# A change to a kernel

A Trainium2 kernel in raw Bass. Each change is traced through the code before it is run; then its result is given, and at the end why.

## The inputs

From the reference program:

~~~python
kernel_name = 'mk_decoder_postln_d1_seqx_r4_99ec3c'
~~~

The reference program's inputs, by name, type and shape:

~~~text
x: float32 [4, 1024, 256]
ctx_768: float32 [4, 64, 192]
mask_BxS2_bf1: bool [4, 64]
L0_attn_norm1_w: float32 [256]
L0_attn_norm2_w: float32 [256]
L0_attn_in_proj_w: float32 [1024, 256]
L0_attn_in_proj_b: float32 [1024]
L0_attn_conv_w: float32 [512, 1, 4]
L0_attn_conv_b: float32 [512]
L0_attn_x_proj_w: float32 [96, 512]
L0_attn_dt_proj_w: float32 [512, 64]
L0_attn_dt_proj_b: float32 [512]
L0_attn_A_log: float32 [512, 16]
L0_attn_D_ssm: float32 [512]
L0_attn_out_proj_w: float32 [256, 512]
L0_attn_out_proj_b: float32 [256]
L0_attn_proj_write_w: float32 [256, 256]
L0_attn_proj_read_w: float32 [256, 256]
L0_attn_decay: float32 []
L0_xattn_Wq: float32 [256, 256]
L0_xattn_Wk: float32 [192, 256]
L0_xattn_Wv: float32 [192, 256]
L0_xattn_Wo: float32 [256, 256]
L0_ffn_Wg: float32 [256, 8]
L0_ffn_bg: float32 [8]
L0_ffn_W1: float32 [8, 256, 1024]
L0_ffn_b1: float32 [8, 1024]
L0_ffn_W2: float32 [8, 1024, 256]
L0_ffn_b2: float32 [8, 256]
L0_ffn_gamma: float32 [256]
L0_ffn_beta: float32 [256]
~~~

## The kernel

This version passes the check below. Parts that the changes do not touch are left out, as marked.

~~~python
from contextlib import ExitStack
import numpy as np
import concourse.bass as bass
from concourse import mybir
ALU = mybir.AluOpType
ACT = mybir.ActivationFunctionType
AX = mybir.AxisListType
F32 = mybir.dt.float32
BF16 = mybir.dt.bfloat16
I32 = mybir.dt.int32
U32 = mybir.dt.uint32
U8 = mybir.dt.uint8
# ... lines 13 to 27 left out
def decoder_layer(nc, x, ctxT, ctx_mask, norm1_w, norm2_w, in_wT, in_b, conv_w, conv_b, xp_wT, dt_wT, dt_b,
# ... lines 29 to 43 left out
    HALF = T // 2
    JT = HALF // P
# ... lines 46 to 73 left out
    with ExitStack() as ctx:
# ... lines 75 to 150 left out
        xd = carve(HALF)
# ... lines 152 to 244 left out
        consts_step = sem("consts_step")
        consts_ready = sem("consts_ready")
        dve_setup = sem("dve_setup")
        act_setup = sem("act_setup")
        squares = sem("squares")
        root = sem("root")
        inverse = sem("inverse")
        inv_std = sem("inv_std")
        normed = sem("normed")
        tap0_ready = sem("tap0_ready")
        conv_step = sem("conv_step")
        xm_ready = sem("xm_ready")
        soft_abs = sem("soft_abs")
        soft_exp = sem("soft_exp")
        soft_log = sem("soft_log")
        small_found = sem("small_found")
        slope_ready = sem("slope_ready")
        cubic_step = sem("cubic_step")
        series_step = sem("series_step")
        gate_ready = sem("gate_ready")
        replaced = sem("replaced")
        dt_ready = sem("dt_ready")
        dtu_ready = sem("dtu_ready")
        b_by_act = sem("b_by_act")
        b_by_pool = sem("b_by_pool")
        da_ready = sem("da_ready")
        dbu_full = sem("dbu_full")
        scanned = sem("scanned")
        c_stored = sem("c_stored")
        c_loaded = [sem(f"c_loaded{q}") for q in range(4)]
        carried = sem("carried")
        c_weighed = sem("c_weighed")
        summed = sem("summed")
        y_kept = sem("y_kept")
        diag_ready = sem("diag_ready")
        xb_ready = sem("xb_ready")
        sum01 = sem("sum01")
        base_ready = sem("base_ready")
        ln_stats = sem("ln_stats")
        ln_done = sem("ln_done")
        blocks_ready = sem("blocks_ready")
        score_max = sem("score_max")
        expo = sem("expo")
        sum_inv = sem("sum_inv")
        route_step = sem("route_step")
        gap_exp = sem("gap_exp")
        routed = sem("routed")
        steps_ready = sem("steps_ready")
        xs_zeroed = sem("xs_zeroed")
        xs_sorted = sem("xs_sorted")
        xs_loaded = sem("xs_loaded")
        w_ready = [sem("w_ready0"), sem("w_ready1")]
        tileT_full = sem("tileT_full")
        tileT_ready = sem("tileT_ready")
        hid_full = sem("hid_full")
        hid_ready = sem("hid_ready")
        gelu_ready = sem("gelu_ready")
        turn_full = sem("turn_full")
        hidT_ready = sem("hidT_ready")
        y_full = sem("y_full")
        y_ready = sem("y_ready")
        y_stored = sem("y_stored")
        picked_in = [sem(f"picked_in{q}") for q in range(B)]
        x2_stored = sem("x2_stored")
        x2_first = sem("x2_first")
        x2_middle = sem("x2_middle")
        eps_ready = sem("eps_ready")
        expert_ready = sem("expert_ready")
        fin_step = sem("fin_step")
        fin_root = sem("fin_root")
        stored = sem("stored")
        waits_passed = sem("waits_passed")
        CONSTS = 10
        CHUNKS = NS * KI
        ITEMS = 8
        GROUPS = B // 2
        RUN = ITEMS * CHUNKS
        TAIL = 60
        DA_SLOTS, H_SLOTS, C_SLOTS = 6, 8, 4
        FILL_BANKS = 2
# ... lines 325 to 346 stand in the diff
        for g0 in range(GROUPS):
            for slot_at in range(-1, ITEMS + 1):
                for r in range(CHUNKS):
                    for name, times, shift, by, later in STAGES:
                        if r in times and 0 <= slot_at + shift < ITEMS:
                            now = (g0 * (ITEMS + 2) + slot_at) * CHUNKS + r
                            assert not drained_by[by] or drained_by[by][-1] <= now + later
                            assert len(bg_jobs) < 2 or bg_jobs[-2][2] <= now + 1
                            drained_by[by].append(now + later)
                            bg_at[name, g0 * ITEMS + slot_at + shift, times.index(r)] = (len(bg_jobs), len(drained_by[by]))
                            bg_jobs.append((by, len(drained_by[by]), now + later))
        def filled(name, i, j):
            return bg_at[name, i, j][0] + 1
        def taken(name, i, j):
            return bg_at[name, i, j][1]
        def bg_bank(name, i, j):
            return FILL_BANKS + bg_at[name, i, j][0] % 2
        def alone(engine):
            engine.sem_inc(waits_passed, 1)
        def chunk(c):
            q, n, f = c // CHUNKS, c % CHUNKS // KI, c % KI
            return q, n, f
        def item_at(p):
            q = p // 2
            return p % 2, q, q // 2, q % 2
        def when(c):
            s, r = divmod(c, CHUNKS)
            items = [q if 0 <= q < ITEMS else None for q in (s - 1, s, s + 1, s + 2)]
            return (r, *items)
        order_d = [("score", 0, 0), ("score", 0, 1), ("score", 1, 0), ("score", 1, 1)]
        order_a = []
        for t in range(TT + 2):
            order_d += [("score", t + 2, n) for n in range(2) if t + 2 < TT]
            order_d += [("out", t - 1, 0)] if 1 <= t <= TT else []
            order_a += [("probs", t, n) for n in range(2) if t < TT]
            order_a += [("heads", t - 2, 0)] if t >= 2 else []
        assert len(order_d) == len(order_a) == 3 * TT
        def score_job(t, n):
            return order_d.index(("score", t, n))
        def out_job(t):
            return order_d.index(("out", t, 0))
        def probs_job(t, n):
            return order_a.index(("probs", t, n))
        def heads_job(t):
            return order_a.index(("heads", t, 0))
        GAP_STEP = NT + 1
        SEL_STEP = GAP_STEP + NT + 4
        FIN_NORM = 3 * TT + 1
        FIN_PER = TT + TT + 2 * FIN_NORM + 3
        batch_order = [0, B - 1] + list(range(1, B - 1))
        turn_order = [(k, 2 * q + half) for q in batch_order for half in range(2) for k in range(KD)]
        assert CH == 2 * B and x2_out.offset == x2[:, NT - TT:NT, :].offset
        block = ctx.enter_context(nc.Block())
        loads = [
            (in_w_sb[:, :, :], in_wT.rearrange("(k p) f -> p k f", p=P)),
            (out_w_sb[:, :, :], out_wT.rearrange("(k p) f -> p k f", p=P)),
            (xp_w_sb[:, :, :], xp_wT.rearrange("(k p) f -> p k f", p=P)),
            (dt_w_sb[:, :], dt_wT),
            (write_w_sb[:, :, :], write_wT.rearrange("(k p) f -> p k f", p=P)),
            (read_w_sb[:, :, :], read_wT.rearrange("(k p) f -> p k f", p=P)),
            (wq_sb[:, :, :], Wq.rearrange("(k p) f -> p k f", p=P)),
            (wo_sb[:, :, :], Wo.rearrange("(k p) f -> p k f", p=P)),
            (norm_sb[:, 0, :], norm1_w),
            (norm_sb[:, 1, :], norm2_w),
            (in_b_sb[:, :], in_b),
            (conv_w_sb[:, :, :], conv_w),
            (conv_b_sb[:, :], conv_b),
            (dt_b_sb[:, :], dt_b),
            (d_sb[:, :], D_ssm),
            (alog_sb[:, :, :], A_log),
            (out_b_sb[:, :], out_b.rearrange("(a n) -> a n", a=1).broadcast_to([P, D])),
            (lng[:, 0:1], decay.rearrange("(a n) -> a n", a=1).broadcast_to([P, 1])),
            (mask_u8[:, :, :], ctx_mask.rearrange("(a b) m -> a b m", a=1)),
            (wk_sb[:, :, :], Wk.rearrange("(c p) f -> p c f", p=CP)),
            (wv_sb[:, :, :], Wv.rearrange("(c p) f -> p c f", p=CP)),
            (wg_sb[:, :, :], Wg.rearrange("(k p) f -> p k f", p=P)),
            (bg_sb[:, :], bg.rearrange("(a n) -> a n", a=1).broadcast_to([P, E])),
            (gamma_sb[:, :], gamma.rearrange("(a n) -> a n", a=1).broadcast_to([P, D])),
            (beta_sb[:, :], beta.rearrange("(a n) -> a n", a=1).broadcast_to([P, D])),
        ] + [(ctx_sb[:, :, b, r * M:(r + 1) * M], ctxT[b].rearrange("(c p) m -> p c m", p=CP))
             for b in range(B) for r in range(2)]
        LOADED = 16 * len(loads)
        ZEROED = 16 * (-(-(TILES + 1) // 4) + (TILES - FEWEST) // 4)
        def load_expert(engine, e, r):
            one = bass.ds(e, 1)
            engine.dma_start(w1_sb[:, r, :, :], W1[one].rearrange("a (k p) f -> p (a k) f", p=P)).then_inc(w_ready[r], 16)
            engine.dma_start(w2_sb[:, r, :, :], W2[one].rearrange("a (k p) f -> p (a k) f", p=P)).then_inc(w_ready[r], 16)
            engine.dma_start(b1_sb[:, r, :], b1[one, :].broadcast_to([P, HID])).then_inc(w_ready[r], 16)
            engine.dma_start(b2_sb[:, r, :], b2[one, :].broadcast_to([P, D])).then_inc(w_ready[r], 16)
        def expert_tiles(engine, e):
            return (engine.value_load(bound[0:1, bass.ds(e, 1)], min_val=0, max_val=TILES - 1),
                    engine.value_load(bound[0:1, bass.ds(e + 1, 1)], min_val=2, max_val=TILES))
        @block.sync
        def _(sp):
            sp.sem_inc(x2_stored, 16)
            for u in range(2):
                sp.dma_start(xin[:, u, :, :], x[u].rearrange("(t p) d -> p t d", p=P)).then_inc(x_loaded[u], 16)
            for dst, src in loads[0::2]:
                sp.dma_start(dst, src).then_inc(w_loaded, 16)
            def keep_x2(b):
                sp.wait_ge(ln_done, b * (2 * TT) + 2 * TT)
                sp.dma_start(x2_dram[bass.ds(b * TT, TT)].rearrange("t p d -> p t d"), x2_out).then_inc(x2_stored, 16)
            sp.wait_ge(consts_ready, 1)
            rows = xs_dram.rearrange("(p r) d -> p (r d)", p=P)
            for c in range(-(-(TILES + 1) // 4)):
                lo, hi = c * 4 * D, min((c + 1) * 4 * D, (TILES + 1) * D)
                sp.dma_start(rows[:, lo:hi], zeros[:, 0:hi - lo]).then_inc(xs_zeroed, 16)
            rows = ys_dram[FEWEST * P:TILES * P, :].rearrange("(p r) d -> p (r d)", p=P)
            for c in range((TILES - FEWEST) // 4):
                sp.dma_start(rows[:, c * 4 * D:(c + 1) * 4 * D], zeros[:, :]).then_inc(xs_zeroed, 16)
            def store_c(i):
                sp.wait_ge(bg_by_act, taken("xd", i, 0))
                sp.dma_start(c_dram[i * NS:(i + 1) * NS, :], xd[R + NS:R + 2 * NS, :]).then_inc(c_stored, 16)
            def keep_o2(i, j):
                u, q, m, h = item_at(i % ITEMS)
                sp.wait_ge(bg_by_dve, taken("mo", i, j))
                sp.dma_start(o2_dram[u, h * JT + j], o2_tile[:, j % 2, :]).then_inc(o2_stored[j % 2], 16)
            for g0 in range(GROUPS):
                i0 = g0 * ITEMS
                store_c(i0)
# ... lines 467 to 476 stand in the diff
                        sp.wait_ge(c_weighed, g0 * RUN + (v - C_SLOTS + 1) * KI)
                    sp.dma_start(c_rows[:, v % C_SLOTS, :], c_dram[i * NS + n:i * NS + n + 1, :].broadcast_to([P, HALF]))\
                      .then_inc(c_loaded[v % C_SLOTS], 16)
                for j in range(JT):
                    keep_o2(i0 + ITEMS - 1, j)
                for u in range(2):
                    b = g0 * 2 + u
                    if u == 0:
                        for r in range(2):
                            sp.wait_ge(o2_stored[r], 16 * (g0 + 1) * ITEMS)
                    else:
                        sp.wait_ge(act_drained, job_a(b - 1, "oT", 2 * KD) + RING)
                        sp.wait_ge(base_ready, b * 2)
                    sp.dma_start(o2, o2_dram[u].rearrange("t p d -> p t d")).then_inc(o2_again, 16)
                    if u == 1:
                        sp.wait_ge(ln_done, b * 2 * TT)
                    sp.dma_start(base, x[b].rearrange("(t p) d -> p t d", p=P)).then_inc(x_again, 16)
                    if u == 1:
                        keep_x2(b - 1)
                    sp.wait_ge(sum01, b + 1)
                    if b + 2 < B:
                        sp.dma_start(xin[:, u, :, :], x[b + 2].rearrange("(t p) d -> p t d", p=P)).then_inc(x_loaded[u], 16)
                if g0 + 1 < GROUPS:
                    keep_x2(g0 * 2 + 1)
            sp.wait_ge(x2_stored, 16 * B)
            sp.wait_ge(ln_done, B * 2 * TT)
            sp.dma_start(x2[:, 0:TT, :], x2_dram[0:TT].rearrange("t p d -> p t d")).then_inc(x2_first, 16)
            sp.dma_start(x2[:, TT:NT - TT, :], x2_dram[TT:NT - TT].rearrange("t p d -> p t d")).then_inc(x2_middle, 16)
            sp.wait_ge(xs_sorted, 16 * 2 * NT)
            sp.wait_ge(routed, 1)
            sp.dma_start(tile_in, xs_dram[0:P, :]).then_inc(xs_loaded, 16)
            tiles = sp.value_load(bound[0:1, E:E + 1], min_val=FEWEST, max_val=TILES)
            with sp.Fori(0, tiles) as i:
                sp.wait_ge(tileT_full, i + 2)
                sp.wait_ge(xs_loaded, i * 16 + 16)
                alone(sp)
                sp.dma_start(tile_in, xs_dram[bass.ds(i * P + P, P), :]).then_inc(xs_loaded, 16)
            out_v = out.rearrange("b (t p) d -> p (b t) d", p=P)
            for q in range(B):
                sp.wait_ge(fin_step, FIN_PER * (q + 1))
                sp.dma_start(out_v[:, q * TT:(q + 1) * TT, :], acc[:, q * TT:(q + 1) * TT, :]).then_inc(stored, 16)
            sp.wait_ge(stored, 16 * B)
        @block.gpsimd
        def _(pool):
            pool.memset(zeros[:, :], 0.0).then_inc(consts_ready, 1)
            pool.memset(ident[:, :], 0.0).then_inc(consts_step, 1)
            pool.memset(ones[:, :], 1.0).then_inc(consts_ready, 1)
            pool.memset(headmask[:, :], 1.0 / float(HD) ** 0.5).then_inc(consts_step, 1)
            pool.memset(pairmask[:, :], 1.0).then_inc(consts_step, 1)
            pool.memset(below[:, :], 1.0).then_inc(consts_step, 1)
            pool.iota(iota_i, pattern=[[1, T]], base=-1, channel_multiplier=-1).then_inc(consts_ready, 1)
            pool.iota(expert_i[:, :], pattern=[[1, E]], base=0, channel_multiplier=0).then_inc(consts_ready, 1)
            pool.wait_ge(consts_step, 4)
            pool.affine_select(out=below[:, :], in_=below[:, :], compare_op=ALU.is_ge, fill=0.0, base=-1,
                               pattern=[[1, P]], channel_multiplier=-1).then_inc(consts_ready, 1)
            pool.affine_select(out=ident[:, :], in_=ident[:, :], compare_op=ALU.not_equal, fill=1.0, base=0,
                               pattern=[[-1, P]], channel_multiplier=1).then_inc(consts_ready, 1)
            pool.affine_select(out=headmask[:, :], in_=headmask[:, :], compare_op=ALU.is_ge, fill=0.0, base=0,
                               pattern=[[-HD, 8]], channel_multiplier=1).then_inc(consts_step, 1)
            pool.wait_ge(consts_step, 5)
            pool.affine_select(out=headmask[:, :], in_=headmask[:, :], compare_op=ALU.is_ge, fill=0.0, base=HD - 1,
                               pattern=[[HD, 8]], channel_multiplier=-1).then_inc(consts_ready, 1)
            pool.affine_select(out=pairmask[:, 0:1], in_=pairmask[:, 0:1], compare_op=ALU.is_ge, fill=0.0,
                               base=M - 1, pattern=[[0, 1]], channel_multiplier=-1).then_inc(consts_ready, 1)
            pool.affine_select(out=pairmask[:, 1:2], in_=pairmask[:, 1:2], compare_op=ALU.is_ge, fill=0.0,
                               base=-M, pattern=[[0, 1]], channel_multiplier=1).then_inc(consts_ready, 1)
            pool.wait_ge(act_setup, 5)
            pool.affine_select(out=strip[:, :], in_=strip[:, :], compare_op=ALU.is_ge, fill=0.0, base=-1,
                               pattern=[[1, T]], channel_multiplier=-1).then_inc(consts_ready, 1)
            for g0 in range(GROUPS):
                i0 = g0 * ITEMS
                def add_bias(i):
                    u, q, m, h = item_at(i - i0)
                    rows = xin[:, u, h * JT:(h + 1) * JT, :]
                    pool.tensor_tensor(rows, rows, out_b_sb[:, :].unsqueeze(1).broadcast_to([P, JT, D]), ALU.add)\
                        .then_inc(xb_ready, 1)
                def normalise(i):
                    u, q, m, h = item_at(i - i0)
                    if i == i0:
                        pool.wait_ge(x2_stored, g0 * 32 + 16)
# ... lines 557 to 570 left out
                def spread_b(v):
                    q, n = divmod(v, NS)
                    i = i0 + q
                    if n == 0:
                        pool.wait_ge(bg_by_act, taken("uT", i, KI - 1))
                        pool.wait_ge(bg_by_act, taken("bcT", i, 0))
# ... lines 577 to 580 left out
                def weigh_c(c):
                    q, n, f = chunk(c)
                    v = c // KI
                    if f == 0:
                        pool.wait_ge(c_loaded[v % C_SLOTS], 16 * (g0 * ITEMS * NS // C_SLOTS + v // C_SLOTS + 1))
# ... lines 586 to 596 left out
                for c in range(-2 * CHUNKS, RUN + TAIL):
                    r, k, s, p, p2 = when(c)
                    if (c + 6) % KI == 0 and 0 <= (c + 6) // KI < ITEMS * NS:
# ... lines 600 to 602 left out
                    if s is not None and s < 4 and r == XB:
                        add_bias(i0 + s)
                    if p is not None and r == NORM:
                        normalise(i0 + p)
                    if p is not None and r in CUBIC:
                        soften(i0 + p, CUBIC.index(r))
                for u in range(2):
                    b = g0 * 2 + u
                    pool.wait_ge(x_again, b * 16 + 16)
                    if u == 0:
                        pool.wait_ge(bg_by_dve, taken("mo", i0 + ITEMS - 1, JT - 1))
# ... lines 614 to 654 left out
        def _(act):
# ... lines 656 to 671 left out
            def turned(b, stage, dst, scale=None, shift=0, halves_first=True):
                for j in range(2 * KD):
                    k, half = (j % KD, j // KD) if halves_first else (j // 2, j % 2)
                    kw = {} if scale is None else {"scale": scale[:, k:k + 1]}
# ... lines 676 to 680 left out
            for g0 in range(GROUPS):
                i0 = g0 * ITEMS
# ... lines 683 to 762 left out
                for c in range(-2 * CHUNKS, RUN + TAIL):
# ... lines 764 to 766 left out
                    for j in range(JS):
                        if (c + 6 - j) % KI == 0 and 0 <= (c + 6 - j) // KI < ITEMS * NS:
                            spread_b((c + 6 - j) // KI, j)
                    if k is not None and r == KEEP_Y:
                        keep_y(i0 + k)
                    if p2 is not None and r in SQUARE:
                        square(i0 + p2, SQUARE.index(r))
                    if p is not None and r - 1 in XNT:
                        j = XNT.index(r - 1)
# ... lines 776 to 778 left out
                    if p is not None and r - 1 in IN:
                        last_tap(i0 + p, IN.index(r - 1))
                    if s is not None and r - 1 in GATE:
                        f = GATE.index(r - 1)
                        if f == 0 and s >= 1:
                            act.wait_ge(bg_by_dve, taken("turn", i0 + s - 1, JT - 1))
                        bg_drain("gate", i0 + s, f, gate[:, f, :], ACT.Identity, bias=in_b_sb[:, KI + f:KI + f + 1])
                    if p is not None and r == SILU:
                        silu_conv(i0 + p)
                    if k is not None and r == SILU:
                        silu_gate(i0 + k)
                    if p is not None and r - 1 in XD:
                        i = i0 + p
                        act.wait_ge(c_stored, 16 * i)
                        bg_drain("xd", i, 0, xd[0:R + 2 * NS, :], rows=R + 2 * NS)
                    if p is not None and r - 1 in BCT:
                        i = i0 + p
                        act.wait_ge(bg_full, filled("bcT", i, 0))
                        act.activation(bc[:, p % 2, :, :], psD[:, bg_bank("bcT", i, 0), 0:JT * 2 * NS]
                                       .rearrange("p (t c) -> p t c", t=JT), ACT.Copy).then_inc(bg_by_act, 1)
                    if p is not None and r - 1 in Z:
                        decline(i0 + p, Z.index(r - 1))
                    if p is not None:
                        for f in range(KI):
                            if r == SLOPE[f]:
                                slope(i0 + p, f)
                    if r == LOGS:
                        if p is not None:
                            logarithms(i0 + p)
                        if p2 is not None:
                            log_rms(i0 + p2)
                    if p2 is not None and r == RMS:
                        find_rms(i0 + p2)
                    if p is not None and r - 1 in UT:
                        i, f = i0 + p, UT.index(r - 1)
# ... lines 814 to 876 left out
        def _(pe):
# ... lines 878 to 881 left out
            def turn(b, stage, src, ready=None, first=0):
                for j in range(2 * KD):
                    k, half = j % KD, j // KD
                    if ready is not None and k == 0:
# ... lines 886 to 913 left out
            for g0 in range(GROUPS):
                i0 = g0 * ITEMS
# ... lines 916 to 920 left out
                def turn_y(i, j):
                    pe.wait_ge(y_kept, i * JT + j + 1)
                    claim_bg("turn", i, j)
                    for f in range(KI):
                        mm = pe.transpose(psD[:, bg_bank("turn", i, j), f * P:(f + 1) * P], yT[:, j, f * P:(f + 1) * P], ident[:, :])
                    mm.then_inc(bg_full, 1)
                def leave(i, j):
                    claim_bg("mo", i, j)
                    pe.wait_ge(bg_by_dve, taken("turn", i, j))
                    product(psD[:, bg_bank("mo", i, j), 0:D], [(y[:, j % 2, f, :], out_w_sb[:, f, :]) for f in range(KI)])\
                        .then_inc(bg_full, 1)
                def turn_xn(i, k):
                    pe.wait_ge(normed, (i + 1) * JT)
                    claim_bg("xnT", i, k)
                    for t in range(JT):
                        mm = pe.transpose(psD[:, bg_bank("xnT", i, k), t * P:(t + 1) * P], xn[:, t, k * P:(k + 1) * P], ident[:, :])
                    mm.then_inc(bg_full, 1)
                def project_in(name, i, f, column):
                    pe.wait_ge(bg_by_act, taken("xnT", i, KD - 1))
                    claim_bg(name, i, f)
                    product(psD[:, bg_bank(name, i, f), :],
                            [(in_w_sb[:, k, column * P:(column + 1) * P], xnT[:, i % 2, k, :]) for k in range(KD)])\
                        .then_inc(bg_full, 1)
                def project_x(i):
                    claim_bg("xd", i, 0)
                    for k in range(KI):
                        pe.wait_ge(xm_ready, i * KI + k + 1)
                        mm = pe.matmul(psD[0:R + 2 * NS, bg_bank("xd", i, 0), :], xp_w_sb[:, k, :], xm[:, k, :],
                                       start=k == 0, stop=k == KI - 1)
                    mm.then_inc(bg_full, 1)
                def turn_bc(i):
                    claim_bg("bcT", i, 0)
                    pe.wait_ge(bg_by_act, taken("xd", i, 0))
                    for t in range(JT):
                        mm = pe.transpose(psD[:, bg_bank("bcT", i, 0), t * 2 * NS:(t + 1) * 2 * NS],
                                          xd[R:R + 2 * NS, t * P:(t + 1) * P], ident[R:R + 2 * NS, R:R + 2 * NS])
                    mm.then_inc(bg_full, 1)
                def project_dt(i, f):
                    claim_bg("z", i, f)
                    pe.matmul(psD[:, bg_bank("z", i, f), :], dt_w_sb[:, f * P:(f + 1) * P], xd[0:R, :],
                              start=True, stop=True).then_inc(bg_full, 1)
                def turn_u(i, f):
                    pe.wait_ge(dtu_ready, i * KI + f + 1)
                    claim_bg("uT", i, f)
                    for t in range(JT):
                        mm = pe.transpose(psD[:, bg_bank("uT", i, f), t * P:(t + 1) * P], dtu[:, f, t * P:(t + 1) * P], ident[:, :])
                    mm.then_inc(bg_full, 1)
                def fill(c):
                    if c % KI == 0:
                        pe.wait_ge(b_by_act, JS * (g0 * ITEMS * NS + c // KI + 1))
                        pe.wait_ge(b_by_pool, g0 * ITEMS * NS + c // KI + 1)
                    if c >= FILL_BANKS:
                        pe.wait_ge(scanned, g0 * RUN + c - FILL_BANKS + 1)
                    for j in range(JT):
                        mm = pe.transpose(psD[:, c % FILL_BANKS, j * P:(j + 1) * P],
                                          g[:, (c // KI) % 2, j, c % KI * P:(c % KI + 1) * P], ident[:, :])
                    mm.then_inc(dbu_full, 1)
                def open_y(i):
                    for j in range(JT):
                        if i > i0:
                            pe.wait_ge(y_kept, (i - 1) * JT + j + 1)
                        for f in range(KI):
                            mm = pe.matmul(psA[:, j, f * P:(f + 1) * P], xm[:, f, j * P:(j + 1) * P], diag_d[:, f, :],
                                           start=f == 0, stop=False, skip_group_check=True)
                        mm.then_inc(opened, 1)
                def add_y(c):
                    q, n, f = chunk(c)
                    if c % CHUNKS == 0:
                        open_y(i0 + q)
                    pe.wait_ge(c_weighed, g0 * RUN + c + 1)
                    for j in range(JT):
                        mm = pe.matmul(psA[:, j, f * P:(f + 1) * P], h_ring[:, c % H_SLOTS, j * P:(j + 1) * P], ident[:, :],
                                       is_transpose=True, start=False, stop=n == NS - 1, skip_group_check=True)
                    mm.then_inc(summed, 1)
                claim_a(job_a(2 * g0, "oT", 0) + RING - 1)
                claim_d(job_d(2 * g0, "mem", 0) + RING - 1)
                if g0 == 0:
                    pe.wait_ge(diag_ready, KI)
                for c in range(-2 * CHUNKS, RUN + TAIL):
                    r, k, s, p, p2 = when(c)
                    if 0 <= c + FILL_AHEAD < RUN:
                        fill(c + FILL_AHEAD)
                    if 0 <= c - SUM_AFTER < RUN:
                        add_y(c - SUM_AFTER)
                    if k is not None and r in MO:
                        leave(i0 + k, MO.index(r))
                    if p is not None and r in XNT:
                        turn_xn(i0 + p, XNT.index(r))
                    if p is not None and r in IN:
                        project_in("in", i0 + p, IN.index(r), IN.index(r))
                    if p is not None and r in XD:
# ... lines 1012 to 1021 stand in the diff
                        project_in("gate", i0 + s, GATE.index(r), KI + GATE.index(r))
                pe.wait_ge(bg_by_dve, taken("mo", i0 + ITEMS - 1, JT - 1))
                for u in range(2):
                    b = g0 * 2 + u
                    pe.wait_ge(o2_again, b * 16 + 16)
                    turn(b, "oT", o2)
                    pe.wait_ge(act_drained, job_a(b, "oT", 2 * KD) + RING)
                    pe.wait_ge(blocks_ready, b * 3 + 1)
                    for j in range(TT // 2):
                        claim_a(job_a(b, "v", j))
                        token_rows(bank_a("v", j), psA, 2 * j, oT[:, :, 1:T + 1], write_w_sb, KD).then_inc(act_full, 1)
                    for j, (i, half) in enumerate(MEM_S):
                        lo, hi = max(P * i, half * HALF), (half + 1) * HALF
                        claim_d(job_d(b, "mem", j))
                        product(psD[:, bank_d("mem", j), 0:hi - lo],
                                [(oT[:, k, P * i:P * i + P], oT[:, k, 1 + lo:1 + hi]) for k in range(KD)]).then_inc(dve_full, 1)
                    pe.wait_ge(act_drained, job_a(b, "v", TT // 2) + RING)
                    pe.wait_ge(dve_drained, job_d(b, "mem", len(MEM_S)) + RING)
                    for j in range(2 * KD):
                        k, half = j // 2, j % 2
                        claim_a(job_a(b, "rT", j))
                        tiles = [i for i in range(TT) if (i, half) in MEM_S]
                        for i in tiles:
                            lo, hi = max(P * i, half * HALF), (half + 1) * HALF
                            at0 = sm_first[(i, half)]
                            mm = pe.matmul(psA[:, bank_a("rT", j), lo - half * HALF:HALF], v_sb[:, i, k * P:(k + 1) * P],
                                           sm_flat[:, at0:at0 + hi - lo], start=i == 0, stop=i == tiles[-1])
                        mm.then_inc(act_full, 1)
                    pe.wait_ge(act_drained, job_a(b, "rT", 2 * KD) + RING)
                    for j in range(TT // 2):
                        claim_d(job_d(b, "rp", j))
                        token_rows(bank_d("rp", j), psD, 2 * j, rT, read_w_sb, KD).then_inc(dve_full, 1)
                    turn(b, "xaT", xa, ln_done, b * (2 * TT))
                    for j in range(2 * KD):
                        f, half = j // 2, j % 2
                        if f == 0:
                            pe.wait_ge(act_drained, job_a(b, "xaT", (half + 1) * KD) + RING)
                        claim_a(job_a(b, "qT", j))
                        product(psA[:, bank_a("qT", j), :], [(wq_sb[:, k, f * P:(f + 1) * P],
                                xaT[:, k, half * HALF:(half + 1) * HALF]) for k in range(KD)]).then_inc(act_full, 1)
                    pe.wait_ge(act_drained, job_a(b, "qT", 2 * KD) + RING)
                    pe.wait_ge(blocks_ready, b * 3 + 3)
                    def scores(t):
                        for n in range(2):
                            j = score_job(t, n)
                            claim_d(job_d(b, "score", j))
                            bank = psD[:, bank_d("score", j), :]
                            pe.matmul(bank, qT[:, n, t * P:(t + 1) * P], kblk[:, n, :, :].rearrange("p h m -> p (h m)"),
                                      start=True, stop=False)
                            pe.matmul(bank.rearrange("p (h m) -> p h m", h=8), mask_ones[:, :], mask_row[0:1, bass.ds(b, 1), :].broadcast_to([1, 8, M]),
                                      start=False, stop=True).then_inc(dve_full, 1)
                    def turn_probs(t):
                        for n in range(2):
                            j = probs_job(t, n)
                            pe.wait_ge(expo, b * (2 * TT) + (2 * t + n + 1))
                            claim_a(job_a(b, "probs", j))
                            for q in range(4):
                                mm = pe.transpose(psA[:, bank_a("probs", j), q * P:(q + 1) * P],
                                                  prob[:, t % 4, n, q * P:(q + 1) * P], ident[:, :])
                            mm.then_inc(act_full, 1)
                    def weigh(t):
                        j = out_job(t)
                        claim_d(job_d(b, "score", j))
                        pe.wait_ge(act_drained, job_a(b, "probs", probs_job(t, 1)) + 1 + RING)
                        for q in range(HEADS // 2):
                            mm = pe.matmul(psD[:, bank_d("score", j), q * 2 * VW:(q + 1) * 2 * VW],
                                           probT[:, t % 4, q // 4, (q % 4) * P:(q % 4 + 1) * P],
                                           vblk[:, q, :, :].rearrange("p h d -> p (h d)"), start=True, stop=True)
                        mm.then_inc(dve_full, 1)
                    def turn_heads(t):
                        j = heads_job(t)
                        pe.wait_ge(dve_drained, job_d(b, "score", out_job(t)) + 1 + RING)
                        claim_a(job_a(b, "probs", j))
                        for k in range(KD):
                            mm = pe.transpose(psA[:, bank_a("probs", j), k * P:(k + 1) * P],
                                              att[:, t % 2, k * P:(k + 1) * P], ident[:, :])
                        mm.then_inc(act_full, 1)
                    scores(0)
                    scores(1)
                    for t in range(TT + 2):
# ... lines 1102 to 1121 left out
            def logits(q):
                j = batch_order.index(q)
# ... lines 1124 to 1197 left out
        def _(dve):
# ... lines 1199 to 1269 left out
            for g0 in range(GROUPS):
                i0 = g0 * ITEMS
# ... lines 1272 to 1274 left out
                def gate_y(i, j):
                    if j == 0:
                        dve.wait_ge(gate_ready, KI * (i + 1))
                    bank = bg_wait("turn", i, j)
                    dve.tensor_tensor(y[:, j % 2, :, :], bank.rearrange("p (k t) -> p k t", k=KI),
                                      gate[:, :, j * P:(j + 1) * P], ALU.mult).then_inc(bg_by_dve, 1)
                def leave(i, j):
# ... lines 1282 to 1288 left out
                    else:
                        earlier = g0 * ITEMS + (i - i0 - 4) * 2 + j // 2
# ... lines 1291 to 1351 left out
                for c in range(-2 * CHUNKS, RUN + TAIL):
# ... lines 1353 to 1355 left out
                    if p is not None and r == 0 and item_at(p)[3] == 1:
# ... lines 1357 to 1359 left out
                    if k is not None and r - 1 in MO:
                        leave(i0 + k, MO.index(r - 1))
                    if p is not None:
                        for f in range(KI):
                            for tap in range(TAPS - 1):
                                if r == IN[f] + 4 - tap:
                                    convolve(i0 + p, f, tap)
                        if r - 2 in Z:
                            add_dt_b(i0 + p, Z.index(r - 2))
                    if k is not None and r - 1 in TURN:
                        gate_y(i0 + k, TURN.index(r - 1))
                    if p is not None:
                        for f in range(KI):
                            if r == SMALL[f]:
                                find_small(i0 + p, f)
                            if r == SERIES[f]:
                                expand(i0 + p, f)
                            if r == REPLACE[f]:
                                replace(i0 + p, f)
                            if r == FINISH[f]:
                                finish_dt(i0 + p, f)
                            if r == TIMES[f]:
# ... lines 1382 to 1608 left out
~~~

## The check

Each version is built for the chip and then run in the instruction-level simulator with its race detector on. The run must end, and the outputs must be finite and agree with the reference within bounds. A version can fail by a data race, a semaphore race, a deadlock, NaN or inf, wrong values, a read of memory that it has not written, or a refusal by the build. The simulator fills memory that was never written with NaN and refuses most reads of bytes that still belong to an earlier tile.

## Change 1, to the kernel above

~~~diff
--- before.py
+++ after.py
@@ -325,22 +325,21 @@
         FILL_AHEAD, SUM_AFTER, DECAY_AHEAD, WEIGH_AFTER = 2, 6, 4, 4
         XB, NORM, KEEP_Y = 1, 1, 6
         XNT = [3, 4]
-        SQUARE = [4, 5, 8, 9]
-        IN = [7, 9, 11, 13]
-        SILU = 19
-        XD, BCT = [22], [24]
-        Z = [25, 27, 29, 31]
-        SLOPE, LOGS, RMS = [33, 33, 40, 41], 34, 36
-        SMALL = [33, 34, 35, 36]
-        CUBIC = [35, 36, 42, 43]
-        SERIES = [37, 38, 44, 45]
-        REPLACE, FINISH, TIMES = [38, 39, 45, 46], [39, 40, 46, 47], [40, 41, 47, 48]
-        UT = [43, 44, 50, 51]
-        TURN = [32, 35, 38, 41]
-        MO = [34, 37, 40, 43]
-        GATE = [46, 48, 52, 54]
+        IN = [6, 9, 12, 15]
+        SQUARE = [8, 11, 14, 17]
+        SILU = 21
+        XD, BCT = [23], [25]
+        TURN, MO = [24, 25, 27, 29], [26, 27, 29, 31]
+        Z = [29, 31, 33, 35]
+        SLOPE, LOGS, RMS = [33, 35, 43, 44], 38, 40
+        SMALL = [34, 36, 40, 46]
+        CUBIC = [35, 37, 45, 46]
+        SERIES = [38, 39, 47, 49]
+        REPLACE, FINISH, TIMES = [41, 42, 48, 50], [43, 44, 51, 52], [45, 46, 53, 54]
+        GATE = [38, 40, 42, 44]
+        UT = [47, 48, 55, 56]
         STAGES = (("mo", MO, -1, "dve", 1), ("xnT", XNT, 1, "act", 1), ("in", IN, 1, "dve", 4),
-                  ("xd", XD, 1, "act", 1), ("bcT", BCT, 1, "act", 1), ("z", Z, 1, "dve", 2), ("turn", TURN, -1, "dve", 1),
+                  ("xd", XD, 1, "act", 1), ("bcT", BCT, 1, "act", 1), ("turn", TURN, -1, "dve", 1), ("z", Z, 1, "dve", 2),
                   ("uT", UT, 1, "act", 1), ("gate", GATE, 0, "act", 1))
         bg_at, drained_by = {}, {"act": [], "dve": []}
         bg_jobs = []
@@ -467,10 +466,12 @@
                 for v in range(ITEMS * NS):
                     q, n = divmod(v, NS)
                     i = i0 + q
-                    if n == 11 and q + 1 < ITEMS:
+                    if n == 8 and q + 1 < ITEMS:
                         store_c(i + 1)
-                    if n >= 12 and q - 1 >= 4:
-                        keep_o2(i - 1, n - 12)
+                    if q - 1 >= 4:
+                        for j in range(JT):
+                            if n == 8 + max(j, 1):
+                                keep_o2(i - 1, j)
                     if n == 0:
                         sp.wait_ge(c_stored, 16 * (i + 1))
                     if v >= C_SLOTS:
@@ -1012,10 +1013,10 @@
                         project_x(i0 + p)
                     if p is not None and r in BCT:
                         turn_bc(i0 + p)
+                    if k is not None and r in TURN:
+                        turn_y(i0 + k, TURN.index(r))
                     if p is not None and r in Z:
                         project_dt(i0 + p, Z.index(r))
-                    if k is not None and r in TURN:
-                        turn_y(i0 + k, TURN.index(r))
                     if p is not None and r in UT:
                         turn_u(i0 + p, UT.index(r))
                     if s is not None and r in GATE:
~~~

### Trace

1. Hunks, in order.
   - Stage table: new rounds for IN, SQUARE, SILU, XD, BCT, TURN, MO, Z, the softplus steps, GATE and UT. This touches the background banks of psD, `bg_full`, `bg_by_act`, `bg_by_dve`, `y`, `gate`, `xm`, `xd`, and the softplus buffers.
   - STAGES: "turn" moves ahead of "z", which alters bank numbers and drain counts.
   - SP: `store_c(i + 1)` moves from n = 11 to n = 8. `keep_o2(i - 1, j)` moves from n = 12..15 to n = 9, 9, 10, 11.
   - PE: `turn_y` is issued before `project_dt`.

2. Build asserts. NS = 16 and KI = 4 (n = 12..15 served JT = 4 and IN has four entries), so CHUNKS is 64. The job list of a middle slot, as (round, drain round), is:
   - xnT (3,4), (4,5); in (6,10), (9,13), (12,16), (15,19); xd (23,24); turn0 (24,25); bcT (25,26); turn1 (25,26)
   - mo0 (26,27); mo1 (27,28); turn2 (27,28); mo2 (29,30); turn3 (29,30); z0 (29,31); mo3 (31,32); z1 (31,33); z2 (33,35); z3 (35,37)
   - gate (38,39), (40,41), (42,43), (44,45); uT (47,48), (48,49), (55,56), (56,57)

   The bank assert needs the job two back drained by now + 1. Tight cases: turn1 has turn0 at 25 <= 26; mo0 has bcT at 26 <= 27; turn2 has mo0 at 27 <= 28; z0 has mo2 at 30 <= 30; z1 has z0 at 31 <= 32; in2 has in0 at 10 <= 13. DVE drains run 25, 26, 27, 28, 28, 30, 30, 31, 32, 33, 35, 37. ACT drains also rise. Both asserts hold.

3. Does PE issue in table order? The PE body now runs mo, xnT, in, xd, bcT, turn, z, uT, gate, the order of STAGES. At r = 29 it issues mo2, turn3, z0; at r = 25, bcT then turn1. The counts of `filled` match.

4. Does DVE drain in counted order? Its body has `leave`, `convolve`, `add_dt_b`, `gate_y`. At r = 28 it runs mo1 then turn2, and at r = 30 mo2 then turn3, both as counted. `add_dt_b` falls at 31, 33, 35, 37, apart from the turn rounds 25, 26, 28, 30 and the mo rounds 27, 28, 30, 32. The `in` drains end at 10, 13, 16, 19. On ACT no two counted drains share a round. `taken` stays true.

5. `y[:, j % 2]` has two slots. `gate_y(2)` overwrites the slot that `leave(0)` reads. Its `bg_wait("turn", i, j)` waits for the fill of turn2, PE job order mo0 (26) < turn2 (27). The Trainium skill's TensorE page says matmuls complete in program order, so the fill count covers mo0. turn3 at 29 likewise follows mo1 at 27; the next item's turn0 follows mo2, and its turn1 follows mo3. In the other direction `leave` has `pe.wait_ge(bg_by_dve, taken("turn", i, j))`: leave(0) at 26 needs round 25, leave(3) at 31 needs round 30. Closed both ways.

6. Is `gate` overwritten early? The drain of gate0 at 39 waits on `taken("turn", i0 + s - 1, JT - 1)`, reached at round 30. `silu_gate` of item k runs at 21 and `gate_y` waits for `KI * (i + 1)` of `gate_ready` at 25. Closed.

7. SP and `c_rows`. At row v, SP waits for weighing of row v - 4, about pool round 4v - 9. For n = 8, `store_c` waits on the xd drain at 24, while of SP's work xd itself waits directly only on `c_stored, 16 * i`, the previous store. Row 8 is then loaded, needed from chunk 32 with the weigh at 36. No loop.

8. `keep_o2`. At n = 9, j = 0 and 1 wait for mo0 (27) and mo1 (28). DVE reaches 28 with h_ring needing `summed` to about chunk 20, hence rows up to 5; rows up to 8 are issued. Row 9 follows, wanted at 40. At n = 10, j = 2 waits for mo2 at 30, whose tile slot needs the store of j = 0, already issued. At n = 11, j = 3 waits for mo3 at 32, needing the store of j = 1. Row 10 before it needs row 6 weighed, round 31. The order of stores stays 0, 1, 2, 3, so `earlier` and the two parity semaphores keep their counts. Items 4..6 are kept in q = 5..7, and item 7 after the loop. Closed.

9. UT and the next item. TIMES is 45, 46, 53, 54, before UT at 47, 48, 55, 56; the last drain is ACT round 57. `spread_b` for the next item starts at r = 58 on ACT and pool, and pool waits for `taken("uT", i, KI - 1)`. One round of margin, and the order on ACT is right, so no cycle. Decay runs four ahead, from r = 60, after FINISH at 52.

10. `xm`: `silu_conv` at 21 follows the last tap at 19. `open_y` reads it in PE round 6 of the next slot, before the rewrite that begins with `last_tap` at 7. XD at 23 waits on `xm_ready`. SQUARE at 8..17 stays before LOGS at 38, where `log_rms` runs, and before mo drains.

11. Softplus order. decline is at 30, 32, 34, 36. SLOPE[0] = 33 and SLOPE[1] = 35 now precede the last decline, where before all declines (26..32) came first. Would `slope` wait for the whole item? The body is left out; its printed call is per f. SLOPE[2] = 43 follows REPLACE[0] = 41 and SLOPE[3] = 44 follows REPLACE[1] = 42, so a two-slot scratch is respected.

12. On DVE, series1 (39) now precedes replace0 (41); before, the f loop at r = 38 ran replace0 first. Only one shared series buffer would break this. SMALL[3] = 46 comes after LOGS = 38; a wait of LOGS on all four masks would lock, since DVE round 46 needs decay from ACT round 42. These bodies are left out; no printed line shows either dependence.

13. Weighing. The printed asserts, counts, banks and SP waits all close. Riskiest visible access is `gate_y` writing `y[:, j % 2]`, closed by the turn fill behind the earlier `leave` on PE. What remains is the unprinted softplus waits, where a deadlock or race is possible but unsupported. The forecast is a pass.

Verdict before the run: it passes the check (chance of passing: 70 in 100).

### Result

The version passed the check. It also gave the right result on a Trainium2 chip.

## Why change 1 passed

A near version deadlocked:

~~~text
DeadlockException: Deadlock detected!
simulate(): machine quiescent with 21 timeline(s) still parked — deadlock:
  core 0 I-15644: parked on SemWait { wait: SyncWait { sync_type: semaphore, id: 112, ant_name: Some("bg_by_dve"), wait_mode: sem_ge_imm, wait_value: Some(90), wait_reg: None }, receive_overhead_ns: 29 }
  core 0 I-2079: parked on SemWait { wait: SyncWait { sync_type: semaphore, id: 145, ant_name: Some("scanned"), wait_mode: sem_ge_imm, wait_value: Some(352), wait_reg: None }, receive_overhead_ns: 35 }
[cut]
~~~

From that version to this one:

~~~diff
--- before.py
+++ after.py
@@ -467,8 +467,10 @@
                     q, n = divmod(v, NS)
                     i = i0 + q
-                    if n == 11 and q + 1 < ITEMS:
+                    if n == 8 and q + 1 < ITEMS:
                         store_c(i + 1)
-                    if n >= 12 and q - 1 >= 4:
-                        keep_o2(i - 1, n - 12)
+                    if q - 1 >= 4:
+                        for j in range(JT):
+                            if n == 8 + max(j, 1):
+                                keep_o2(i - 1, j)
                     if n == 0:
                         sp.wait_ge(c_stored, 16 * (i + 1))
~~~

The riskiest place is the two-slot `o2_tile[:, j % 2, :]`. DVE's third `leave` reuses the slot of j = 0, so it needs that store (its wait is left out; `earlier = ...` points to it). The new table drains mo2 in round 30 instead of 41.

Near version, slot 5: the end of slot 4 gives `bg_by_dve` 80. Four `in` drains, turn0, turn1, mo0, mo1 and turn2 make 89, so the parked 90 is item 4's mo2. SP kept j = 0 only at `n >= 12`, after row 11 (v = 91). That row's `c_weighed` wait is (91 - 4 + 1) * 4 = 352. Weighing chunk 351 needs `scanned` 352, the other parked value, and chunk 351 is round 31. DVE sits in round 30 waiting for the store, so the ring closes. The message names no engines: PE claiming z0's bank is the likely waiter on 90, and SP on row 11 the likely missing link.

Now `if n == 8 + max(j, 1)` puts the stores of j = 0 and 1 before row 9. Row 8 needs only `c_weighed` 340, whose last chunk is round 19, and mo0 and mo1 drain in rounds 27 and 28. The old table was safe because mo2 came ten rounds after round 31. The rule comes from code and message: SP is one queue, so a store behind a row wait inherits that wait.

The trace in hindsight. Step 8 decided it: it set the `keep_o2` waits against the row loads and saw that mo2's tile slot needs the store of j = 0, already issued by n = 10. It did not work out what the old n = 12 position would do with the new table, which is where the near version locked. Steps 11 and 12 rested on left-out softplus bodies, and step 8's slot wait on a left-out DVE line. The result settles the doubts of steps 11 and 12 for this version: neither the LOGS lock nor the series-buffer race appeared in the simulator, and the separate chip run gave the right result.

To carry over. When a schedule moves a consumer that reuses a two-slot buffer earlier, find the queue that frees the slot and check that every wait issued before the freeing store can be met by work earlier than the consumer.
